# Four graph-network layers, each with residual add and layer norm

A Trainium2 kernel in Tile, and a series of changes to it. Each change is traced through the code, then its result is given.

The kernel takes 128 graphs in 32 groups of four; per group it runs four graph layers, each followed by a residual add and layer norm on the resident `x` tile. The 512-wide products use a seven-product block scheme on TensorE, while Vector, Scalar and GpSimd form block sums, norms and softmax, and sync DMAs load, store and turn tiles through DRAM scratch. `Plan` first records its calls as `Op`s (the TensorE calls of one `unit` share an `Op`) whose predecessors come from block-wise writer and reader tracking. `schedule` then adds the old tile's ops as predecessors wherever a tag's slot is reused, list-schedules all ops with estimated durations (TensorE in recorded order), and `emit` issues them in that order under `tc.manual_schedule()`. Tile gives each tile its slot at its first write.

## The reference

~~~python
import numpy as np
import jax
import jax.numpy as jnp
def _softmax(x, axis=-1):
    return jax.nn.softmax(x, axis=axis)
def _gelu(x):
    return jax.nn.gelu(x, approximate=True)
def _silu(x):
    return jax.nn.silu(x)
def _sigmoid(x):
    return jax.nn.sigmoid(x)
def _layernorm(x, axis=-1, eps=1e-5):
    m = jnp.mean(x, axis=axis, keepdims=True)
    v = jnp.var(x, axis=axis, keepdims=True)
    return (x - m) / jnp.sqrt(v + eps)
def _scatter_add(tgt, idx, src, axis=0):
    return tgt.at[idx].add(src)
def _segment_sum(src, seg, n):
    return jax.ops.segment_sum(src, seg, n)
kernel_name = 'mk_adj_resnorm_d4_adj_512_bc7d25'
def setup_inputs(seed: int = 0):
    np.random.seed(seed)
    _w = jnp.asarray
    def _rec_inputs():
        import jax
        import jax.numpy as jnp
        _gk = jax.random.key(seed)
        x = -0.0002928 + 1 * jax.random.normal(jax.random.fold_in(_gk, 1), (128, 128, 512), jnp.float32)
        _a = jax.random.bernoulli(jax.random.fold_in(_gk, 2), 0.125, (128, 128, 128))
        _a = jnp.logical_or(_a, jnp.eye(128, dtype=bool))
        _af = _a.astype(jnp.float32)
        _af = _af * jax.random.uniform(jax.random.fold_in(_gk, 3), (128, 128, 128), jnp.float32, 0.05, 1)
        adj = _af
        return x, adj
    x, adj = _rec_inputs()
    def _L0_gnn_setup():
        import jax, jax.numpy as jnp
        import numpy as np
        N = 8192
        F = 512
        C = 512
        key = jax.random.key(seed)
        k1, k2, k3 = jax.random.split(key, 3)
        X = jax.random.normal(k1, (1, N, F), dtype=jnp.float32)
        A = jax.random.uniform(k2, (1, N, N), dtype=jnp.float32)
        kernel = jax.random.normal(k3, (F, C), dtype=jnp.float32) * (1.0 / np.sqrt(F))
        bias = jnp.zeros((C,), dtype=jnp.float32)
        return {'X': X, 'A': A, 'kernel': kernel, 'bias': bias}
    _L0_gnn_all = _L0_gnn_setup()
    _L0_gnn_in = {k: v for k, v in _L0_gnn_all.items() if k in ('kernel', 'bias', )}
    del _L0_gnn_all
    def _L1_gnn_setup():
        import jax, jax.numpy as jnp
        import numpy as np
        IN_DIM = 512
        ATT_DIM = 64
        B, N = (4, 4096)
        key = jax.random.key(seed)
        k1, k2, k3, k4 = jax.random.split(key, 4)
        x = jax.random.normal(k1, (B, N, IN_DIM), dtype=jnp.float32)
        adj_matrix = (jax.random.uniform(k2, (B, N, N)) < 0.05).astype(jnp.float32)
        W_qk = jax.random.normal(k3, (2 * ATT_DIM, IN_DIM), dtype=jnp.float32) / np.sqrt(IN_DIM)
        W_v = jax.random.normal(k4, (IN_DIM, IN_DIM), dtype=jnp.float32) / np.sqrt(IN_DIM)
        return {'x': x, 'adj_matrix': adj_matrix, 'W_qk': W_qk, 'W_v': W_v}
    _L1_gnn_all = _L1_gnn_setup()
    _L1_gnn_in = {k: v for k, v in _L1_gnn_all.items() if k in ('W_qk', 'W_v', )}
    del _L1_gnn_all
    def _L2_gnn_setup():
        import jax, jax.numpy as jnp
        import numpy as np
        EPS = 1e-06
        key = jax.random.key(seed)
        k1, k2, k3 = jax.random.split(key, 3)
        B, N, F, O = (8, 4096, 512, 512)
        x = jax.random.normal(k1, (B, N, F), dtype=jnp.float32)
        adj = jax.random.uniform(k2, (B, N, N), dtype=jnp.float32)
        W = jax.random.normal(k3, (O, 2 * F), dtype=jnp.float32) * (1.0 / np.sqrt(2 * F))
        return {'x': x, 'adj': adj, 'W': W}
    _L2_gnn_all = _L2_gnn_setup()
    _L2_gnn_in = {k: v for k, v in _L2_gnn_all.items() if k in ('W', )}
    del _L2_gnn_all
    def _L3_gnn_setup():
        import jax, jax.numpy as jnp
        import numpy as np
        B, N, F_IN, F_OUT = (8, 2048, 512, 512)
        key = jax.random.key(seed)
        k1, k2, k3, k4 = jax.random.split(key, 4)
        X = jax.random.normal(k1, (B, N, F_IN), dtype=jnp.float32)
        A = jax.random.uniform(k2, (B, N, N), dtype=jnp.float32)
        bound = 1.0 / np.sqrt(F_IN)
        W = jax.random.uniform(k3, (F_IN, F_OUT), dtype=jnp.float32, minval=-bound, maxval=bound)
        b = jax.random.uniform(k4, (F_OUT,), dtype=jnp.float32, minval=-bound, maxval=bound)
        return {'X': X, 'A': A, 'W': W, 'b': b}
    _L3_gnn_all = _L3_gnn_setup()
    _L3_gnn_in = {k: v for k, v in _L3_gnn_all.items() if k in ('W', 'b', )}
    del _L3_gnn_all
    return {
        "x": x,
        "adj": adj,
        "L0_gnn_kernel": _L0_gnn_in["kernel"],
        "L0_gnn_bias": _L0_gnn_in["bias"],
        "L1_gnn_W_qk": _L1_gnn_in["W_qk"],
        "L1_gnn_W_v": _L1_gnn_in["W_v"],
        "L2_gnn_W": _L2_gnn_in["W"],
        "L3_gnn_W": _L3_gnn_in["W"],
        "L3_gnn_b": _L3_gnn_in["b"],
    }
def reference(x, adj, L0_gnn_kernel, L0_gnn_bias, L1_gnn_W_qk, L1_gnn_W_v, L2_gnn_W, L3_gnn_W, L3_gnn_b):
    import jax
    import jax.numpy as jnp
    def _L0_gnn_ref(X, A, kernel, bias):
        import jax, jax.numpy as jnp
        import numpy as np
        N = 8192
        F = 512
        C = 512
        Ah = A + jnp.eye(A.shape[-1], dtype=A.dtype)[None, :, :]
        dh = jax.lax.rsqrt(jnp.sum(Ah, axis=-1))
        An = dh[:, :, None] * Ah * dh[:, None, :]
        out = jnp.einsum('bnm,bmf,fc->bnc', An, X, kernel) + bias
        return jax.nn.relu(out)
    def _L1_gnn_ref(x, adj_matrix, W_qk, W_v):
        import jax, jax.numpy as jnp
        import numpy as np
        IN_DIM = 512
        ATT_DIM = 64
        B, N = (4, 4096)
        qk = jnp.einsum('bnd,ed->bne', x, W_qk)
        q, k = jnp.split(qk, 2, axis=-1)
        v = jnp.einsum('bnd,ed->bne', x, W_v)
        inv_scale = 1.0 / ATT_DIM ** 0.5
        scores = jnp.einsum('bnd,bmd->bnm', q, k) * inv_scale
        w = jnp.sum(scores * adj_matrix, axis=-1, keepdims=True)
        w = jax.nn.softmax(w, axis=1)
        return w * v
    def _L2_gnn_ref(x, adj, W):
        import jax, jax.numpy as jnp
        import numpy as np
        EPS = 1e-06
        deg = jnp.sum(adj, axis=-1, keepdims=True)
        agg = jnp.einsum('bij,bjf->bif', adj, x) / jnp.maximum(deg, EPS)
        cat = jnp.concatenate([x, agg], axis=2)
        out = jnp.einsum('bnf,of->bno', cat, W)
        return jax.nn.relu(out)
    def _L3_gnn_ref(X, A, W, b):
        import jax, jax.numpy as jnp
        import numpy as np
        B, N, F_IN, F_OUT = (8, 2048, 512, 512)
        A_hat = A + jnp.eye(A.shape[-1], dtype=A.dtype)
        d_inv_sqrt = A_hat.sum(axis=-1) ** (-0.5)
        L = A_hat * d_inv_sqrt[:, :, None] * d_inv_sqrt[:, None, :]
        x = X @ W + b
        return jnp.einsum('bij,bjf->bif', L, x)
    x = _layernorm(x + _L0_gnn_ref(x, adj, L0_gnn_kernel, L0_gnn_bias), axis=-1)
    x = _layernorm(x + _L1_gnn_ref(x, adj, L1_gnn_W_qk, L1_gnn_W_v), axis=-1)
    x = _layernorm(x + _L2_gnn_ref(x, adj, L2_gnn_W), axis=-1)
    x = _layernorm(x + _L3_gnn_ref(x, adj, L3_gnn_W, L3_gnn_b), axis=-1)
    return x
~~~

## The kernel

This version passes the check below.

~~~python
from contextlib import ExitStack, contextmanager
import numpy as np
import concourse.bass as bass
import concourse.tile as tile
from concourse import mybir
from concourse.masks import make_identity
from concourse._compat import with_exitstack
FP = mybir.dt.float32
AF = mybir.ActivationFunctionType
ALU = mybir.AluOpType
AX = mybir.AxisListType
P = 128
K = 32
Q = P // K
G = 4
F = 512
C = F // P
H = F // 2
ATT = 64
LN_EPS = 1e-5
DEG_EPS = 1e-6
B11, T1, B21, B22, T2, T3, T4 = range(7)
class Ref:
    def __init__(self, tile_, steps, idx, quads):
        self.tile, self.steps, self.idx, self.quads = tile_, steps, idx, quads
    def __getitem__(self, key):
        k = key if isinstance(key, tuple) else (key,)
        quads = self.quads
        if k[0] != slice(None):
            start, stop, _ = k[0].indices(P)
            quads = range(start // 32, (stop + 31) // 32)
        return Ref(self.tile, self.steps + (lambda v: v[key],), self.idx[k[1:]], quads)
    def rearrange(self, pattern, **sizes):
        left, right = (s.split()[1:] for s in pattern.replace("(", " ( ").replace(")", " ) ").split("->"))
        groups, names, inside = [], [], False
        for s in left:
            if s in "()":
                inside = s == "("
                if inside:
                    groups.append([])
            else:
                if not inside:
                    groups.append([])
                groups[-1].append(s)
        dims = {}
        for g, n in zip(groups, self.idx.shape):
            known = [sizes[s] for s in g if s in sizes]
            for s in g:
                dims[s] = sizes.get(s, n // int(np.prod(known, dtype=int)))
        names = [s for g in groups for s in g]
        order = [s for s in right if s not in "()"]
        idx = self.idx.reshape([dims[s] for s in names]).transpose([names.index(s) for s in order])
        shape, inside = [], False
        for s in right:
            if s == "(":
                inside, size = True, 1
            elif s == ")":
                inside = False
                shape.append(size)
            elif inside:
                size *= dims[s]
            else:
                shape.append(dims[s])
        return Ref(self.tile, self.steps + (lambda v: v.rearrange(pattern, **sizes),), idx.reshape(shape), self.quads)
    def to_broadcast(self, shape):
        return Ref(self.tile, self.steps + (lambda v: v.to_broadcast(shape),),
                   np.broadcast_to(self.idx, shape[1:]), self.quads)
    def real(self):
        v = self.tile.real()
        for s in self.steps:
            v = s(v)
        return v
    def blocks(self):
        return [(q, b) for b in np.unique(self.idx // 32).tolist() for q in self.quads]
class Whole(Ref):
    def __init__(self, tile_, steps=()):
        super().__init__(tile_, steps, np.zeros(1, dtype=int), range(1))
    def __getitem__(self, key):
        return Whole(self.tile, self.steps + (lambda v: v[key],))
    def rearrange(self, pattern, **sizes):
        return Whole(self.tile, self.steps + (lambda v: v.rearrange(pattern, **sizes),))
class Planned:
    def __init__(self, pool, shape, dtype, kw):
        self.args = pool, shape, dtype, kw
        self.value, self.ops, self.writer, self.readers = None, [], {}, {}
    def real(self):
        if self.value is None:
            pool, shape, dtype, kw = self.args
            self.value = pool.tile(shape, dtype, **kw)
        return self.value
class Op:
    def __init__(self, engine):
        self.engine, self.dur, self.lat, self.calls, self.preds, self.succs = engine, 0, 0, [], set(), []
        self.last, self.start, self.end = float("inf"), None, None
class Plan:
    ENGINES = ("tensor", "vector", "scalar", "gpsimd", "sync")
    HOP = 200
    def __init__(self, nc, est):
        self.nc, self.est, self.ops, self.tags, self.group, self.dram = nc, est, [], {}, None, None
        for e in self.ENGINES:
            setattr(self, e, Recorder(self, e))
    def tile(self, pool, shape, tag, name, bufs):
        t = Planned(pool, shape, FP, dict(tag=tag, name=name, bufs=bufs))
        self.tags.setdefault((id(pool), tag, bufs), []).append(t)
        if pool is self.dram:
            return Whole(t)
        return Ref(t, (), np.arange(int(np.prod(shape[1:]))).reshape(shape[1:]), range(P // 32))
    @contextmanager
    def unit(self):
        self.group = Op("tensor")
        yield
        self.close()
    def close(self):
        op, self.group = self.group, None
        self.ops.append(op)
    def record(self, engine, method, args, kw):
        op = self.group if self.group is not None and engine == "tensor" else Op(engine)
        op.calls.append((method, args, kw))
        dur, op.lat = self.est(engine, method, args, kw)
        op.dur += dur
        out = kw.get("out", args[0] if args else None)
        outs = [v for v in (out, kw.get("accum_out")) if isinstance(v, Ref)]
        ins = [v for k, v in list(enumerate(args)) + list(kw.items())
               if isinstance(v, Ref) and v is not out and k != "accum_out"]
        for v in ins:
            self.touch(op, v, False)
        for v in outs:
            self.touch(op, v, True)
        op.preds.discard(op)
        if op is not self.group:
            self.ops.append(op)
    def touch(self, op, ref, write):
        t = ref.tile
        if not t.ops or t.ops[-1] is not op:
            t.ops.append(op)
        for b in ref.blocks():
            if isinstance(ref, Whole):
                if write:
                    t.writer.setdefault(b, []).append(op)
                else:
                    op.preds.update(t.writer[b])
                continue
            w = t.writer.get(b)
            if w is not None:
                op.preds.add(w)
            if write:
                op.preds.update(t.readers.pop(b, ()))
                t.writer[b] = op
            else:
                t.readers.setdefault(b, set()).add(op)
    def schedule(self):
        number = {op: i for i, op in enumerate(self.ops)}
        for (_, tag, bufs), tiles in self.tags.items():
            used = []
            for t in sorted((t for t in tiles if t.ops), key=lambda t: number[t.ops[0]]):
                if len(used) == bufs:
                    old = used.pop(min(range(bufs), key=lambda i: number[used[i].ops[-1]]))
                    assert number[old.ops[-1]] < number[t.ops[0]], (tag, bufs)
                    for op in t.ops:
                        if op.preds.isdisjoint(t.ops):
                            op.preds.update(old.ops)
                used.append(t)
        now = 0
        for op in self.ops:
            assert all(number[p] < number[op] for p in op.preds)
            for p in op.preds:
                p.succs.append(op)
            if op.engine == "tensor":
                op.last = now
                now += op.dur
        for op in reversed(self.ops):
            due = min([s.last - self.hop(op, s) for s in op.succs], default=now)
            op.last = min(op.last, due - op.dur)
        queue = {e: [] for e in self.ENGINES}
        waiting = {op: len(op.preds) for op in self.ops}
        free = dict.fromkeys(self.ENGINES, 0)
        pe = [op for op in self.ops if op.engine == "tensor"]
        for op in self.ops:
            if not op.preds:
                queue[op.engine].append((0, number[op], op))
        done = []
        while len(done) < len(self.ops):
            best = None
            for e in self.ENGINES:
                q = queue[e]
                if e == "tensor":
                    q = [c for c in q if c[2] is pe[0]]
                if not q:
                    continue
                at = max(free[e], min(c[0] for c in q))
                pick = min((c for c in q if c[0] <= at), key=lambda c: (c[2].last, c[1]))
                for c in q:
                    if at < c[0] < at + pick[2].dur and c[2].last < at + pick[2].dur and c[2].last < pick[2].last:
                        pick, at = c, c[0]
                if best is None or at < best[0]:
                    best = at, e, pick
            at, e, pick = best
            queue[e].remove(pick)
            op = pick[2]
            op.start, op.end = at, at + op.dur
            free[e] = op.end
            if e == "tensor":
                pe.pop(0)
            done.append(op)
            for s in op.succs:
                waiting[s] -= 1
                if not waiting[s]:
                    queue[s.engine].append((max(p.end + self.hop(p, s) for p in s.preds), number[s], s))
        return done
    def hop(self, p, s):
        return p.lat if p.engine == s.engine and p.engine != "sync" else p.lat + self.HOP
    def emit(self):
        for op in self.schedule():
            for method, args, kw in op.calls:
                getattr(getattr(self.nc, op.engine), method)(
                    *[v.real() if isinstance(v, Ref) else v for v in args],
                    **{k: v.real() if isinstance(v, Ref) else v for k, v in kw.items()})
class Recorder:
    def __init__(self, plan, engine):
        self.plan, self.engine = plan, engine
    def __getattr__(self, method):
        return lambda *args, **kw: self.plan.record(self.engine, method, args, kw)
class Pool:
    def __init__(self, plan, pool, bufs):
        self.plan, self.pool, self.bufs = plan, pool, bufs
    def tile(self, shape, dtype, tag, name, bufs=None):
        return self.plan.tile(self.pool, shape, tag, name, bufs or self.bufs)
def estimate(engine, method, args, kw):
    out = args[0]
    n = out.idx.size if isinstance(out, Ref) else 0
    if engine == "tensor":
        return (max(109, 0.85 * n) if method == "transpose" else 2 * max(100, 0.833 * n + 2.5)), 100
    if method == "dma_start":
        size = max(int(np.prod(v.shape)) if isinstance(v, bass.AP) else v.idx.size * 32 * len(v.quads) for v in args)
        return max(450, 4 * size / 190) if engine == "sync" else 450, 2500
    if engine == "scalar":
        return (380 if method == "activation" else 160) + 0.83 * n, 0
    if engine == "gpsimd":
        if ALU.pow in args:
            return 400 + 150 * n, 0
        return 200 + 2.09 * n, 0
    if method in ("bn_stats", "tensor_reduce"):
        n = args[1].idx.size
    return 160 + 1.04 * n, 0
@with_exitstack
def kernel_body(
    ctx: ExitStack,
    tc: tile.TileContext,
    x: bass.AP,
    adj: bass.AP,
    w0: bass.AP,
    b0: bass.AP,
    wqkT: bass.AP,
    wvT: bass.AP,
    w2T: bass.AP,
    w3: bass.AP,
    b3: bass.AP,
    out: bass.AP,
):
    nc = Plan(tc.nc, estimate)
    B = x.shape[0]
    NT = B // G
    const = Pool(nc, ctx.enter_context(tc.tile_pool(name="const", bufs=1)), 1)
    xp = Pool(nc, ctx.enter_context(tc.tile_pool(name="xp", bufs=3)), 3)
    ap = Pool(nc, ctx.enter_context(tc.tile_pool(name="ap", bufs=2)), 2)
    tp = Pool(nc, ctx.enter_context(tc.tile_pool(name="tp", bufs=4)), 4)
    sp = Pool(nc, ctx.enter_context(tc.tile_pool(name="sp", bufs=4)), 4)
    ps_b = Pool(nc, ctx.enter_context(tc.tile_pool(name="ps_b", bufs=5, space=bass.MemoryType.PSUM)), 5)
    nc.dram = ctx.enter_context(tc.tile_pool(name="scratch", bufs=2, space=bass.MemoryType.DRAM))
    scratch = Pool(nc, nc.dram, 2)
    ps_t = Pool(nc, ctx.enter_context(tc.tile_pool(name="ps_t", bufs=3, space=bass.MemoryType.PSUM)), 3)
    ctx.enter_context(tc.manual_schedule())
    st = {}
    def load(t):
        a = ap.tile([P, G, P], FP, tag="adj", name=f"adj_{t}", bufs=2)
        nc.sync.dma_start(a, adj[t * G:(t + 1) * G].rearrange("g n m -> n g m"))
        xi = xp.tile([P, G, F], FP, tag="x", name=f"x_{t}")
        nc.sync.dma_start(xi, x[t * G:(t + 1) * G].rearrange("g n f -> n g f"))
        st["adj", t], st["x", t] = a, xi
    load(0)
    def weight(src, name, queue, turned=False):
        w = const.tile([P, 7, 2, H], FP, tag=name, name=name)
        for h in range(2):
            for j in range(2):
                s = src[:, j * H:(j + 1) * H]
                if turned:
                    s = s.rearrange("(b h c k) m -> h b k c m", b=Q, h=2, c=2)[h]
                    for b in range(Q):
                        queue.dma_start(w[b * K:(b + 1) * K, 2 * h + j], s[b])
                else:
                    queue.dma_start(w[:, 2 * h + j], s.rearrange("(h c p) m -> h p c m", h=2, c=2)[h])
        return w
    def weight_sums(w, eng):
        eng.tensor_tensor(w[:, T3], w[:, B22], w[:, T1], ALU.subtract)
        eng.tensor_tensor(w[:, T1], w[:, T1], w[:, B11], ALU.subtract)
        eng.tensor_tensor(w[:, T2], w[:, B22], w[:, T1], ALU.subtract)
        eng.tensor_tensor(w[:, T4], w[:, B21], w[:, T2], ALU.subtract)
    def broadcast_row(src, name, queue):
        r = const.tile([P, F], FP, tag=name, name=name)
        queue.dma_start(r, bass.AP(tensor=src.tensor, offset=src.offset, ap=[[0, P], [1, F]]))
        return r
    ident = const.tile([P, P], FP, tag="ident", name="ident")
    make_identity(tc.nc, ident.real())
    nhalf = const.tile([P, G], FP, tag="nhalf", name="nhalf")
    nc.vector.memset(nhalf, -0.5)
    w0_sb = weight(w0, "w0_sb", nc.scalar)
    b0_sb = broadcast_row(b0, "b0_sb", nc.scalar)
    wqk_sb = const.tile([P, C, 2 * ATT], FP, tag="wqk_sb", name="wqk_sb")
    nc.sync.dma_start(wqk_sb, wqkT.rearrange("(c p) m -> p c m", p=P))
    wv_sb = weight(wvT, "wv_sb", nc.sync)
    load(1)
    w2x_sb = weight(w2T[0:F, :], "w2x_sb", nc.sync, turned=True)
    w2a_sb = weight(w2T[F:2 * F, :], "w2a_sb", nc.sync)
    w3_sb = weight(w3, "w3_sb", nc.sync)
    b3_sb = broadcast_row(b3, "b3_sb", nc.sync)
    def per_graph(v):
        return v[:, :, None].to_broadcast([P, G, P])
    def prep_rows(t):
        a = st["adj", t]
        deg = sp.tile([P, G], FP, tag="deg", name=f"deg_{t}")
        nc.vector.tensor_reduce(deg, a, AX.X, ALU.add)
        dh = sp.tile([P, G], FP, tag="dh", name=f"dh_{t}")
        nc.vector.tensor_scalar(dh, deg, 1.0, None, ALU.add)
        d = sp.tile([P, G], FP, tag="d", name=f"d_{t}")
        nc.gpsimd.tensor_tensor(d, dh, nhalf, ALU.pow)
        dm = sp.tile([P, G], FP, tag="dm", name=f"dm_{t}")
        nc.vector.tensor_scalar(dm, deg, DEG_EPS, None, ALU.max)
        rdeg = sp.tile([P, G], FP, tag="rdeg", name=f"rdeg_{t}")
        nc.vector.reciprocal(rdeg, dm)
        ana = ap.tile([P, 2, G, P], FP, tag="ana", name=f"ana_{t}", bufs=1)
        nc.vector.tensor_tensor(ana[:, 0], a, ident[:, None, :].to_broadcast([P, G, P]), ALU.add)
        nc.vector.tensor_tensor(ana[:, 0], ana[:, 0], per_graph(d), ALU.mult)
        nc.vector.tensor_tensor(ana[:, 1], a, per_graph(rdeg), ALU.mult)
        st["ana", t], st["d", t], st["dm", t] = ana, d, dm
    def prep_tiles(t):
        st["anT", t] = ap.tile([P, G, P], FP, tag="anT", name=f"anT_{t}", bufs=3)
        st["arT", t] = ap.tile([P, G, P], FP, tag="arT", name=f"arT_{t}", bufs=2)
        return st["anT", t], st["arT", t], st.pop(("ana", t)), st["d", t]
    def prep_transpose(t):
        anT, arT, ana, d = prep_tiles(t)
        for i, done in ((0, lambda p: nc.vector.tensor_tensor(anT, p, per_graph(d), ALU.mult)),
                        (1, lambda p: nc.scalar.copy(arT, p))):
            p = ps_t.tile([P, G, P], FP, tag="pt", name=f"p_a{i}_{t}")
            with nc.unit():
                for g in range(G):
                    nc.tensor.transpose(p[:, g, :], ana[:, i, g, :], ident)
            done(p)
    def prep_turn(t):
        anT, arT, ana, d = prep_tiles(t)
        s = scratch.tile([Q, P, 2 * G, K], FP, tag="sa", name=f"sa_{t}")
        for b in range(Q):
            nc.sync.dma_start(s[b], ana[:, :, :, b * K:(b + 1) * K].rearrange("p k g j -> p (k g) j"))
        y = ap.tile([P, Q, 2 * G, K], FP, tag="ya", name=f"ya_{t}", bufs=1)
        for b in range(Q):
            nc.sync.dma_start(y[b * K:(b + 1) * K], s[b].rearrange("(a i) e j -> i a e j", i=K))
        nc.vector.transpose(anT.rearrange("p g (a i) -> p a g i", a=Q), y[:, :, 0:G, :])
        nc.vector.tensor_tensor(anT, anT, per_graph(d), ALU.mult)
        nc.vector.transpose(arT.rearrange("p g (a i) -> p a g i", a=Q), y[:, :, G:2 * G, :])
    def left(name, t):
        st[name, t] = tp.tile([P, G, C, P], FP, tag="left", name=f"{name}_{t}")
    def aggregate(name, t, g, aT):
        xin = st["x", t]
        p = ps_t.tile([P, C, P], FP, tag="pt", name=f"p_{name}_{t}_{g}")
        with nc.unit():
            for c in range(C):
                nc.tensor.matmul(p[:, c, :], xin[:, g, c * P:(c + 1) * P], aT[:, g, :], start=True, stop=True)
        nc.scalar.copy(st[name, t][:, g], p)
    def transpose_x(name, t, g):
        xin = st["x", t]
        p = ps_t.tile([P, C, P], FP, tag="pt", name=f"p_{name}_{t}_{g}")
        with nc.unit():
            for c in range(C):
                nc.tensor.transpose(p[:, c, :], xin[:, g, c * P:(c + 1) * P], ident)
        nc.scalar.copy(st[name, t][:, g], p)
    def turn_x(name, t, r):
        z = st["x", t].rearrange("p (q r) f -> p q r f", r=2)[:, :, r]
        s = scratch.tile([Q, P, 2, P], FP, tag="sx", name=f"{name}s_{t}_{r}")
        for q in range(2):
            nc.sync.dma_start(s[:, :, q].rearrange("b n f -> n b f"), z[:, q].rearrange("p (b f) -> p b f", b=Q))
        y = tp.tile([P, Q, 2, P], FP, tag="y", name=f"{name}y_{t}_{r}", bufs=2)
        for b in range(Q):
            nc.sync.dma_start(y[b * K:(b + 1) * K], s[b].rearrange("(a i) q f -> i a q f", i=K))
        for q in range(2):
            nc.vector.transpose(st[name, t][:, 2 * q + r].rearrange("p c (a i) -> p a c i", a=Q),
                                y[:, :, q].rearrange("p a (c j) -> p a c j", c=C))
    def left_sums(name, t, eng=nc.gpsimd):
        a = st[name, t].rearrange("p (q r) (h c) n -> p q r h c n", r=2, h=2)
        a11, a12, a21, a22 = a[:, :, 0, 0], a[:, :, 0, 1], a[:, :, 1, 0], a[:, :, 1, 1]
        s1, s2, s3, s4 = (tp.tile([P, 2, 2, P], FP, tag=f"s{i}", name=f"{name}s{i}_{t}", bufs=3) for i in (1, 2, 3, 4))
        eng.tensor_tensor(s1, a21, a22, ALU.add)
        eng.tensor_tensor(s2, s1, a11, ALU.subtract)
        eng.tensor_tensor(s3, a11, a21, ALU.subtract)
        eng.tensor_tensor(s4, a12, s2, ALU.subtract)
        st[name, t] = {B11: a11, B21: a12, B22: s4, T4: a22, T1: s1, T2: s2, T3: s3}
    tails = []
    def finish_tails():
        while tails:
            tails.pop(0)()
    def project(name, t, parts, first, c11, fin, hooks=None, after=lambda: None, early=True):
        hooks = hooks or {}
        def region():
            return ps_b.tile([P, 2, H], FP, tag="pb", name=f"p_{name}_{t}")
        def product(p, k, fresh):
            with nc.unit():
                for q in range(2):
                    for i, (left_, w) in enumerate(parts):
                        for c in range(2):
                            nc.tensor.matmul(p[:, q, :], left_[k][:, q, c, :], w[:, k, c, :],
                                             start=(fresh and q == 0 and i == 0 and c == 0),
                                             stop=(i == len(parts) - 1 and c == 1), skip_group_check=True)
            for f in hooks.get(k, ()):
                f()
        def block(tag):
            return tp.tile([P, 2, H], FP, tag=tag, name=f"{tag}_{name}_{t}", bufs=1 if tag in ("u5", "sb") else 2)
        g, q, v = region(), None, None
        product(g, B11, True)
        sa, sb = first(g, block)
        finish_tails()
        if early:
            product(g, B21, False)
            c11(g, block)
        q = region()
        product(q, T1, True)
        u5 = block("u5")
        nc.vector.tensor_tensor(u5, q, sb, ALU.add)
        if not early:
            product(g, B21, False)
            c11(g, block)
        v = region()
        product(v, T2, True)
        u2 = block("u2")
        nc.vector.tensor_tensor(u2, v, sb, ALU.add)
        product(q, B22, False)
        nc.vector.tensor_tensor(u2, q, u2, ALU.add)
        fin(0, 1, u2)
        norm_stats(name, t, 0)
        product(v, T3, False)
        nc.vector.tensor_tensor(u5, v, u5, ALU.add)
        fin(1, 1, u5)
        def tail():
            product(v, T4, False)
            nc.vector.tensor_tensor(sa, v, sa, ALU.add)
            fin(1, 0, sa)
            norm_stats(name, t, 1)
            after()
        tails.append(tail)
    def half(z, r, h):
        return z.rearrange("p (q r) f -> p q r f", r=2)[:, :, r, h * H:(h + 1) * H]
    def copy_first(p, block):
        s = block("s")
        nc.scalar.copy(s, p)
        return s, s
    def norm_stats(name, t, r):
        z = st["x", t]
        mv = sp.tile([P, 2, 2], FP, tag="mv", name=f"mv{name}_{t}_{r}")
        for q in range(2):
            s = sp.tile([P, 6], FP, tag="bn", name=f"bn{name}_{t}_{r}_{q}")
            nc.vector.bn_stats(s, z[:, 2 * q + r, :])
            nc.vector.bn_aggr(mv[:, q, :], s)
        rstd = sp.tile([P, 2], FP, tag="rstd", name=f"rstd{name}_{t}_{r}")
        mr = sp.tile([P, 2], FP, tag="mr", name=f"mr{name}_{t}_{r}")
        nmr = sp.tile([P, 2], FP, tag="nmr", name=f"nmr{name}_{t}_{r}")
        nc.gpsimd.tensor_scalar(rstd, mv[:, :, 1], LN_EPS, None, ALU.add)
        nc.gpsimd.tensor_tensor(rstd, rstd, nhalf[:, 0:2], ALU.pow)
        nc.gpsimd.tensor_tensor(mr, mv[:, :, 0], rstd, ALU.mult)
        nc.scalar.mul(nmr, mr, -1.0)
        for q in range(2):
            zg = z[:, 2 * q + r, :]
            nc.scalar.activation(zg, zg, AF.Identity, bias=nmr[:, q:q + 1], scale=rstd[:, q:q + 1])
    def l0_agg(t, eng=nc.gpsimd):
        left("agg0", t)
        for g in range(G):
            aggregate("agg0", t, g, st["anT", t])
        left_sums("agg0", t, eng)
    def relu_add(t):
        def fin(r, h, blk):
            z = half(st["x", t], r, h)
            nc.vector.scalar_tensor_tensor(z, blk, 0.0, z, ALU.max, ALU.add)
        return fin
    def bias(h):
        return b0_sb[:, None, h * H:(h + 1) * H].to_broadcast([P, 2, H])
    def l0_out(t, hooks=None):
        fin = relu_add(t)
        def first(p, block):
            sa, sb = copy_first(p, block)[0], block("sb")
            nc.gpsimd.tensor_tensor(sb, sa, bias(1), ALU.add)
            nc.gpsimd.tensor_tensor(sa, sa, bias(0), ALU.add)
            return sa, sb
        def c11(p, block):
            c = block("u2")
            nc.vector.tensor_tensor(c, p, bias(0), ALU.add)
            fin(0, 0, c)
        project("o0", t, [(st.pop(("agg0", t)), w0_sb)], first, c11, fin, hooks)
    def l1_xT(t):
        left("xT1", t)
        for g in (0, 2, 1, 3):
            transpose_x("xT1", t, g)
    def l1_qk(t):
        xT = st.pop(("x1T", t))
        p = ps_t.tile([P, G, 2 * ATT], FP, tag="pt", name=f"p_qk_{t}")
        with nc.unit():
            for g in range(G):
                for c in range(C):
                    nc.tensor.matmul(p[:, g, :], xT[:, g, c, :], wqk_sb[:, c, :], start=(c == 0), stop=(c == C - 1))
        kd = tp.tile([P, G, ATT + 1], FP, tag="kd", name=f"kd_{t}", bufs=1)
        nc.scalar.copy(kd[:, :, 0:ATT], p[:, :, ATT:2 * ATT])
        nc.scalar.copy(kd[:, :, ATT], st["d", t])
        qs = tp.tile([P, G, ATT], FP, tag="qs", name=f"qs_{t}", bufs=1)
        nc.scalar.mul(qs, p[:, :, 0:ATT], 1.0 / ATT ** 0.5)
        st["qk", t] = qs, kd
    def l1_scores(t):
        qs, kd = st.pop(("qk", t))
        d, dm = st["d", t], st["dm", t]
        p = ps_t.tile([P, G, ATT + 1], FP, tag="pt", name=f"p_sc_{t}")
        with nc.unit():
            for g in range(G):
                nc.tensor.matmul(p[:, g, :], st["arT", t][:, g, :], kd[:, g, :], start=True, stop=True)
        w = sp.tile([P, G], FP, tag="w", name=f"w_{t}")
        scr = tp.tile([P, G, ATT], FP, tag="scr", name=f"scr_{t}", bufs=1)
        nc.vector.tensor_tensor(scr, p[:, :, 0:ATT], qs, ALU.mult)
        nc.vector.tensor_reduce(w, scr, AX.X, ALU.add)
        nc.vector.tensor_tensor(w, w, dm, ALU.mult)
        rs = sp.tile([P, G], FP, tag="rs", name=f"rs_{t}")
        nc.vector.tensor_tensor(rs, p[:, :, ATT], dm, ALU.mult)
        nc.vector.tensor_tensor(rs, rs, d, ALU.add)
        nc.vector.tensor_tensor(rs, rs, d, ALU.mult)
        st["w", t], st["rs", t] = w, rs
    def l1_softmax(t):
        p = ps_t.tile([P, P], FP, tag="pt", name=f"p_w_{t}")
        nc.tensor.transpose(p[:G, :], st.pop(("w", t)), ident)
        mx = sp.tile([G, 1], FP, tag="mx", name=f"mx_{t}")
        nc.vector.tensor_reduce(mx, p[:G, :], AX.X, ALU.max)
        nmx = sp.tile([G, 1], FP, tag="nmx", name=f"nmx_{t}")
        nc.vector.tensor_scalar(nmx, mx, -1.0, None, ALU.mult)
        e = sp.tile([G, P], FP, tag="e", name=f"e_{t}", bufs=2)
        ssum = sp.tile([G, 1], FP, tag="ssum", name=f"ssum_{t}")
        nc.scalar.activation(e, p[:G, :], AF.Exp, bias=nmx, scale=1.0, accum_out=ssum)
        rsum = sp.tile([G, 1], FP, tag="rsum", name=f"rsum_{t}")
        nc.vector.reciprocal(rsum, ssum)
        nc.vector.tensor_scalar(e, e, rsum, None, ALU.mult)
        st["e", t] = e
    def l1_weights(t):
        p = ps_t.tile([P, P], FP, tag="pt", name=f"p_ws_{t}")
        nc.tensor.transpose(p[:, :G], st.pop(("e", t)), ident[:G, :G])
        ws = sp.tile([P, G], FP, tag="ws", name=f"ws_{t}")
        nc.vector.tensor_copy(ws, p[:, :G])
        st["ws", t] = ws
    def l1_out(t, hooks=None):
        z = st["x", t]
        def fin(r, h, blk):
            for q in range(2):
                g = 2 * q + r
                zg = z[:, g, h * H:(h + 1) * H]
                nc.vector.scalar_tensor_tensor(zg, blk[:, q, :], st["ws", t][:, g:g + 1], zg, ALU.mult, ALU.add)
        project("v", t, [(st.pop(("xT1", t)), wv_sb)], copy_first, lambda p, b: fin(0, 0, p), fin, hooks,
                early=False)
    def l2_turn(t):
        left("xT2", t)
        for r in range(2):
            turn_x("xT2", t, r)
        left_sums("xT2", t)
    def l2_agg(t):
        left("agg2", t)
        for g in (0, 2, 1, 3):
            aggregate("agg2", t, g, st["arT", t])
        left_sums("agg2", t)
    def l2_out(t, hooks=None):
        fin = relu_add(t)
        project("o2", t, [(st.pop(("xT2", t)), w2x_sb), (st.pop(("agg2", t)), w2a_sb)],
                copy_first, lambda p, b: fin(0, 0, p), fin, hooks)
    def l3_agg(t):
        left("agg3", t)
        for g in (0, 2, 1, 3):
            aggregate("agg3", t, g, st["anT", t])
        left_sums("agg3", t)
    def l3_bias(t):
        z = st["x", t]
        for g in range(G):
            nc.vector.scalar_tensor_tensor(z[:, g, :], b3_sb, st["rs", t][:, g:g + 1], z[:, g, :],
                                           ALU.mult, ALU.add)
    def l3_out(t, hooks=None):
        def fin(r, h, blk):
            z = half(st["x", t], r, h)
            nc.vector.tensor_tensor(z, blk, z, ALU.add)
        project("o3", t, [(st.pop(("agg3", t)), w3_sb)], copy_first, lambda p, b: fin(0, 0, p), fin, hooks,
                after=lambda: store(t))
    def store(t):
        nc.sync.dma_start(out[t * G:(t + 1) * G].rearrange("g n f -> n g f"), st["x", t])
        for k in [k for k in st if k[1] == t]:
            del st[k]
    prep_rows(0)
    prep_transpose(0)
    weight_sums(w0_sb, nc.gpsimd)
    l0_agg(0, nc.vector)
    for t in range(NT + 1):
        a, b = t < NT, t >= 1
        more = t + 1 < NT
        u = t - 1
        def scores_in():
            l1_xT(t)
            st["x1T", t] = st["xT1", t]
            left_sums("xT1", t)
        if a:
            l0_out(t)
        if more:
            if b:
                load(t + 1)
            prep_rows(t + 1)
            if b:
                prep_turn(t + 1)
        if not b:
            weight_sums(wv_sb, nc.vector)
            for w in (w2x_sb, w2a_sb, w3_sb):
                weight_sums(w, nc.gpsimd)
        if a and b:
            l2_out(u, {T2: [scores_in], B22: [lambda: l1_qk(t)], T3: [lambda: l1_scores(t)],
                       T4: [lambda: l1_softmax(t)]})
        elif b:
            l2_out(u)
        else:
            finish_tails()
            scores_in()
            l1_qk(t)
            l1_scores(t)
            l1_softmax(t)
            prep_transpose(t + 1)
        if more:
            l0_agg(t + 1)
        finish_tails()
        if a:
            l1_out(t, {T1: [lambda: l1_weights(t)], T3: [lambda: l3_agg(u)] if b else []})
        elif b:
            l3_agg(u)
        if b:
            l3_bias(u)
            l3_out(u)
        else:
            finish_tails()
        if a:
            l2_turn(t)
            l2_agg(t)
    finish_tails()
    nc.emit()
def kernel(**inputs):
    import numpy as np
    import concourse.bacc as bacc
    from concourse.bass_utils import run_bass_kernel_spmd
    layouts = [
        ("x", lambda v: v),
        ("adj", lambda v: v),
        ("L0_gnn_kernel", lambda v: v),
        ("L0_gnn_bias", lambda v: v),
        ("L1_gnn_W_qk", lambda v: v.T),
        ("L1_gnn_W_v", lambda v: v.T),
        ("L2_gnn_W", lambda v: v.T),
        ("L3_gnn_W", lambda v: v),
        ("L3_gnn_b", lambda v: v),
    ]
    nc = bacc.Bacc("TRN2", target_bir_lowering=False, num_devices=1)
    arrays, args = {}, []
    for name, lay in layouts:
        a = np.ascontiguousarray(lay(np.asarray(inputs[name])))
        arrays[f"in_{name}_dram"] = a
        args.append(nc.dram_tensor(f"in_{name}_dram", a.shape, mybir.dt.from_np(a.dtype), kind="ExternalInput").ap())
    shape = inputs["x"].shape
    args.append(nc.dram_tensor("out_0_dram", shape, FP, kind="ExternalOutput").ap())
    with tile.TileContext(nc) as tc:
        kernel_body(tc, *args)
    r = run_bass_kernel_spmd(nc, [arrays], core_ids=[0])
    return r.results[0]["out_0_dram"]
~~~

## The check

Each version is built for the chip and then run in the instruction-level simulator with its race detector on. The run must end, and the outputs must be finite and agree with the reference within bounds. A version can fail by a data race (a PSUM bank conflict among them), a semaphore race, a deadlock, NaN or inf, wrong values, a read of memory that it has not written, or a refusal by the build. The simulator fills memory that was never written with NaN and refuses most reads of bytes that still belong to an earlier tile. Tile gives a tile its slot at its first write; tiles of one tag take their slots in the order in which the code first writes them, while other ready work may be reordered; a deadlock over slots is found when the kernel is built.

## Change 1, to the kernel above

~~~diff
--- before.py
+++ after.py
@@ -134,12 +134,6 @@
         if not t.ops or t.ops[-1] is not op:
             t.ops.append(op)
         for b in ref.blocks():
-            if isinstance(ref, Whole):
-                if write:
-                    t.writer.setdefault(b, []).append(op)
-                else:
-                    op.preds.update(t.writer[b])
-                continue
             w = t.writer.get(b)
             if w is not None:
                 op.preds.add(w)
~~~

The change deletes the `Whole` branch in `Plan.touch`, so the scratch tiles `sa` and `sx` go through the common writer and reader tracking as one block. Two things are to be checked: whether every read of `s[b]` is still planned after all the DMAs that write the bytes it reads, and whether the slot dependencies added in `schedule` still cover every write of a reused scratch tile.

`Whole` is built with `np.zeros(1, dtype=int)` and `range(1)`, and its slices stay `Whole`, so `blocks()` gives the single block (0, 0) for any part of a scratch tile. In `prep_turn` the `Q` = 4 writes come first. Each after the first finds the previous one through `t.writer.get(b)`, takes it as predecessor and replaces it. The four reads find the fourth write and, through it, the other three. In `turn_x` the two writes over `q` chain too, and the reads hang on the second. Every read of `s[b]` is planned after all DMAs that fill it.

In `schedule` the test is `op.preds.isdisjoint(t.ops)`. Only the first write of a scratch tile passes it, since the later writes and the reads hold a predecessor in their own tile. That write receives all of `old.ops`, eight ops for `sa` and six for `sx`; the rest follow it through the chain. `waiting[s]` reaches zero only when every predecessor is in `done`, so a reused slot's old accesses are emitted first.

Verdict: it passes the check.

Result: the version passed the check.

## Change 2, to the kernel above

~~~diff
--- before.py
+++ after.py
@@ -230,9 +230,10 @@
     n = out.idx.size if isinstance(out, Ref) else 0
     if engine == "tensor":
         return (max(109, 0.85 * n) if method == "transpose" else 2 * max(100, 0.833 * n + 2.5)), 100
+    if engine == "sync":
+        return 450, 5000
     if method == "dma_start":
-        size = max(int(np.prod(v.shape)) if isinstance(v, bass.AP) else v.idx.size * 32 * len(v.quads) for v in args)
-        return max(450, 4 * size / 190) if engine == "sync" else 450, 2500
+        return 450, 8000
     if engine == "scalar":
         return (380 if method == "activation" else 160) + 0.83 * n, 0
     if engine == "gpsimd":
@@ -261,7 +262,7 @@
     B = x.shape[0]
     NT = B // G
     const = Pool(nc, ctx.enter_context(tc.tile_pool(name="const", bufs=1)), 1)
-    xp = Pool(nc, ctx.enter_context(tc.tile_pool(name="xp", bufs=3)), 3)
+    xp = Pool(nc, ctx.enter_context(tc.tile_pool(name="xp", bufs=4)), 4)
     ap = Pool(nc, ctx.enter_context(tc.tile_pool(name="ap", bufs=2)), 2)
     tp = Pool(nc, ctx.enter_context(tc.tile_pool(name="tp", bufs=4)), 4)
     sp = Pool(nc, ctx.enter_context(tc.tile_pool(name="sp", bufs=4)), 4)
~~~

The change gives every DMA in `estimate` a fixed duration and a longer latency, and raises pool `xp` from three buffers to four. Two things are to be checked: whether the order `schedule` emits under the new estimates keeps every slot's earlier accesses ahead of its next tile, and whether the fourth `x` tile fits in SBUF beside the other pools.

`estimate` supplies only `op.dur` and `op.lat`. Predecessors come from `touch` and from the slot loop in `schedule`, which works on `number`, the recorded order. An op enters a queue only when `waiting[s]` is zero, so new durations permute ready ops but never place a tile's write ahead of `old.ops`. With four `x` slots the loop keeps four tiles in `used`; the order holds.

An `x` tile is 4 × 512 × 4 bytes = 8 KiB per partition, so `xp` grows from 24 to 32 KiB. `const` holds five weights of 14 KiB, `wqk_sb`, `b0_sb` and `b3_sb` at 2 KiB, and `ident`: 76.5 KiB. `ap` holds `adj` 4, `ana` 4, `anT` 6, `arT` 4 and `ya` 4: 22 KiB.

The Trainium skill's SBUF page leaves 208 KiB per partition after the DMA scratch, so under 77.5 KiB remain. `tp` needs 32 for `left`, 8 for `y`, 24 for `s1` to `s4`, 12 for the blocks and 3 for `kd`, `qs` and `scr`: 79 KiB. `tp` has no room.

Verdict: the build refuses it.

Result: the version was refused by the build.

~~~text
ValueError: Not enough space for pool "tp" with 79.03125 kb per partition, max_allocated=0 in MemoryType.SB. There was 77.3125 kb per partition left
  Pool allocated at kernel.py:267
  line 669, in kernel: kernel_body(tc, *args)
~~~

## Change 3, on top of change 1

~~~diff
--- before.py
+++ after.py
@@ -150,9 +150,7 @@
                 if len(used) == bufs:
                     old = used.pop(min(range(bufs), key=lambda i: number[used[i].ops[-1]]))
                     assert number[old.ops[-1]] < number[t.ops[0]], (tag, bufs)
-                    for op in t.ops:
-                        if op.preds.isdisjoint(t.ops):
-                            op.preds.update(old.ops)
+                    t.ops[0].preds.update(old.ops)
                 used.append(t)
         now = 0
         for op in self.ops:
@@ -342,8 +340,7 @@
     def prep_turn(t):
         anT, arT, ana, d = prep_tiles(t)
         s = scratch.tile([Q, P, 2 * G, K], FP, tag="sa", name=f"sa_{t}")
-        for b in range(Q):
-            nc.sync.dma_start(s[b], ana[:, :, :, b * K:(b + 1) * K].rearrange("p k g j -> p (k g) j"))
+        nc.sync.dma_start(s.rearrange("b n e j -> n e b j"), ana.rearrange("p k g (b j) -> p (k g) b j", b=Q))
         y = ap.tile([P, Q, 2 * G, K], FP, tag="ya", name=f"ya_{t}", bufs=1)
         for b in range(Q):
             nc.sync.dma_start(y[b * K:(b + 1) * K], s[b].rearrange("(a i) e j -> i a e j", i=K))
@@ -369,8 +366,7 @@
     def turn_x(name, t, r):
         z = st["x", t].rearrange("p (q r) f -> p q r f", r=2)[:, :, r]
         s = scratch.tile([Q, P, 2, P], FP, tag="sx", name=f"{name}s_{t}_{r}")
-        for q in range(2):
-            nc.sync.dma_start(s[:, :, q].rearrange("b n f -> n b f"), z[:, q].rearrange("p (b f) -> p b f", b=Q))
+        nc.sync.dma_start(s.rearrange("b n q f -> n q b f"), z.rearrange("p q (b f) -> p q b f", b=Q))
         y = tp.tile([P, Q, 2, P], FP, tag="y", name=f"{name}y_{t}_{r}", bufs=2)
         for b in range(Q):
             nc.sync.dma_start(y[b * K:(b + 1) * K], s[b].rearrange("(a i) q f -> i a q f", i=K))
~~~

The change attaches slot-reuse predecessors to `t.ops[0]` alone and merges the scratch-writing DMAs of `prep_turn` and `turn_x` into one each. Two things are to be checked: whether every write of a reused tile, such as the four into `y`, is emitted after the old tile's last access, and whether each merged DMA's two access patterns match and can be built.

Each of the four DMAs into `y` writes its own quadrant, so only the first, `t.ops[0]`, carries `old.ops`. The same gap is met sooner at `ana`, `bufs=1`, since `y` is first reused in `l2_turn(1)`. For `ana`, `ops[0]` is the add into `ana[:, 0]`; the multiply into `ana[:, 1]` writes other blocks and needs only `a` and `rdeg`.

Sync serves the smallest `last`. For t = 2, `adj` stands behind 33.4 µs of loads and lands by 37.5 µs, so its multiply is planned near 39 µs. On PE, `prep_transpose(1)` follows `l0_out(0)`, a layer norm, `l1_qk(0)`, `l1_scores(0)` and `l1_softmax(0)`, near 42 µs by `estimate`. Vector gets the multiply first, and it waits for the one slot. The t = 1 tile keeps that slot until its transposes; they stand behind the transpose of `w`; `w` comes from Vector ops behind the multiply.

The merged patterns agree, `[128, 8, 4, 32]` for `sa` and `[128, 2, 4, 128]` for `sx`, partitions in dim 0 on the SBUF side. They leave the circle closed.

Verdict: it deadlocks.

Result: the version deadlocked.

~~~text
DeadlockException: Deadlock detected!
Tile ana_2_355 (needed by I-356, InstTensorTensor from kernel.py::207) is waiting for a slot of tag 'ana' of pool 'ap' (bufs=1); all of that tag's slots are held by ana_1_164.
If the tiles on a line above must be live at the same time, raise bufs= for their tag or give some of them another tag.
  line 657, in kernel: with tile.TileContext(nc) as tc:
~~~

## Change 4, to the kernel above

~~~diff
--- before.py
+++ after.py
@@ -411,7 +411,7 @@
             for f in hooks.get(k, ()):
                 f()
         def block(tag):
-            return tp.tile([P, 2, H], FP, tag=tag, name=f"{tag}_{name}_{t}", bufs=1 if tag in ("u5", "sb") else 2)
+            return tp.tile([P, 2, H], FP, tag=tag, name=f"{tag}_{name}_{t}", bufs=2)
         g, q, v = region(), None, None
         product(g, B11, True)
         sa, sb = first(g, block)
@@ -487,7 +487,7 @@
             nc.gpsimd.tensor_tensor(sa, sa, bias(0), ALU.add)
             return sa, sb
         def c11(p, block):
-            c = block("u2")
+            c = block("sb")
             nc.vector.tensor_tensor(c, p, bias(0), ALU.add)
             fin(0, 0, c)
         project("o0", t, [(st.pop(("agg0", t)), w0_sb)], first, c11, fin, hooks)
~~~

The change gives every tag made by `block` two buffers and makes `c11` of `l0_out` take its tile from tag `sb` instead of `u2`. Two things are to be checked: whether `c` occupies a different slot from the live `sb` until `u5` and `u2` have read it, and whether the added `u5` and `sb` buffers fit in SBUF.

In `l0_out`, `first` makes `sb`, then `c11` makes `c` before `u5` and `u2` have read `sb`. No other projection uses the tag, because `copy_first` returns `s, s`. The tag's tiles are thus recorded as `sb`, `c`, `sb`, `c`, with two slots. At the next group's `sb`, the `min` over last ops picks the old `c`, whose `fin(0, 0, c)` is recorded before the `u2` add. The next `c` then takes the old `sb`. A `c` never shares a slot with the `sb` of its own group.

A block tile is 2 × 256 × 4 bytes = 2 KiB per partition. Second buffers for `u5` and `sb` raise `tp` from 79 to 83 KiB. `const` takes 76.5 KiB (five 14 KiB weights, three 2 KiB tiles, `ident`), `xp` 24 and `ap` 22. Together that is about 205.6 KiB of the 208 KiB that the Trainium skill's SBUF page leaves usable, so 2.4 KiB remain.

`sp` needs seventeen tags of four 32-byte slots, 2.1 KiB, and two 512-byte `e` buffers: just over 3 KiB. `sp` does not fit.

Verdict: the build refuses it.

Result: the version was refused by the build.

~~~text
ValueError: Not enough space for pool "sp" with 3.125 kb per partition, max_allocated=0 in MemoryType.SB. There was 2.28125 kb per partition left
  Pool allocated at kernel.py:267
  line 668, in kernel: kernel_body(tc, *args)
~~~

## Change 5, to the kernel above

~~~diff
--- before.py
+++ after.py
@@ -327,7 +327,7 @@
         nc.vector.tensor_scalar(dm, deg, DEG_EPS, None, ALU.max)
         rdeg = sp.tile([P, G], FP, tag="rdeg", name=f"rdeg_{t}")
         nc.vector.reciprocal(rdeg, dm)
-        ana = ap.tile([P, 2, G, P], FP, tag="ana", name=f"ana_{t}", bufs=1)
+        ana = tp.tile([P, 2, G, P], FP, tag="y", name=f"ana_{t}", bufs=3)
         nc.vector.tensor_tensor(ana[:, 0], a, ident[:, None, :].to_broadcast([P, G, P]), ALU.add)
         nc.vector.tensor_tensor(ana[:, 0], ana[:, 0], per_graph(d), ALU.mult)
         nc.vector.tensor_tensor(ana[:, 1], a, per_graph(rdeg), ALU.mult)
@@ -350,7 +350,7 @@
         s = scratch.tile([Q, P, 2 * G, K], FP, tag="sa", name=f"sa_{t}")
         for b in range(Q):
             nc.sync.dma_start(s[b], ana[:, :, :, b * K:(b + 1) * K].rearrange("p k g j -> p (k g) j"))
-        y = ap.tile([P, Q, 2 * G, K], FP, tag="ya", name=f"ya_{t}", bufs=1)
+        y = tp.tile([P, Q, 2 * G, K], FP, tag="y", name=f"ya_{t}", bufs=3)
         for b in range(Q):
             nc.sync.dma_start(y[b * K:(b + 1) * K], s[b].rearrange("(a i) e j -> i a e j", i=K))
         nc.vector.transpose(anT.rearrange("p g (a i) -> p a g i", a=Q), y[:, :, 0:G, :])
~~~

The change moves `ana` and `ya` from pool `ap` to pool `tp` under tag `y` with `bufs=3`, while `turn_x` keeps tag `y` with `bufs=2`. Two things are to be checked: whether `Plan.tags`, keyed by pool, tag and `bufs`, describes the slots Tile really gives tag `y`, and whether each `ana`, `ya` and `turn_x` tile finds a slot whose old accesses are emitted earlier.

`Plan.tile` files tiles under `(id(pool), tag, bufs)`. The tiles `ana` and `ya` go under `tp`, `y`, 3, and the `y` of `turn_x` under `tp`, `y`, 2. `schedule` therefore plans two unrelated slot lists, five slots in all. Tile sees one pool and one tag, and a tag shares a single set of `bufs` slots. The key describes no layout that Tile can build.

Inside each list the reuse is ordered: every tile that reuses a slot takes `old.ops` from one older tile of the same list. Across the lists no slot dependency is added, so five planned tiles could be live on fewer real slots. That second fault is not reached, because the conflict appears as soon as both counts are requested.

`Planned.real` calls `pool.tile(shape, dtype, **kw)` when `emit` issues an op on the tile. `prep_rows(0)` comes first, since `l0_agg(0)` and hence all of `x` after it depend on `ana`; it declares `y` with 3. The first `turn_x`, in `l2_turn(0)`, then declares `y` in the same pool with 2. The tag has two contradictory counts, and the build refuses it.

Verdict: the build refuses it.

Result: the version was refused by the build.

~~~text
AssertionError: In a pool, same tags must have the same bufs, align_bytes and offset, but bufs 2 != 3 or align_bytes 32 != 32 or offset None != None for y
  line 643, in kernel_body: nc.emit()
  line 216, in emit: *[v.real() if isinstance(v, Ref) else v for v in args],
  line 69, in real: v = self.tile.real()
  line 89, in real: self.value = pool.tile(shape, dtype, **kw)
~~~

## Change 6, on top of change 1

~~~diff
--- before.py
+++ after.py
@@ -150,9 +150,7 @@
                 if len(used) == bufs:
                     old = used.pop(min(range(bufs), key=lambda i: number[used[i].ops[-1]]))
                     assert number[old.ops[-1]] < number[t.ops[0]], (tag, bufs)
-                    for op in t.ops:
-                        if op.preds.isdisjoint(t.ops):
-                            op.preds.update(old.ops)
+                    t.ops[0].preds.update(old.ops)
                 used.append(t)
         now = 0
         for op in self.ops:
@@ -369,8 +367,7 @@
     def turn_x(name, t, r):
         z = st["x", t].rearrange("p (q r) f -> p q r f", r=2)[:, :, r]
         s = scratch.tile([Q, P, 2, P], FP, tag="sx", name=f"{name}s_{t}_{r}")
-        for q in range(2):
-            nc.sync.dma_start(s[:, :, q].rearrange("b n f -> n b f"), z[:, q].rearrange("p (b f) -> p b f", b=Q))
+        nc.sync.dma_start(s.rearrange("b n q f -> n q b f"), z.rearrange("p q (b f) -> p q b f", b=Q))
         y = tp.tile([P, Q, 2, P], FP, tag="y", name=f"{name}y_{t}_{r}", bufs=2)
         for b in range(Q):
             nc.sync.dma_start(y[b * K:(b + 1) * K], s[b].rearrange("(a i) q f -> i a q f", i=K))
~~~

The change attaches slot-reuse predecessors to `t.ops[0]` alone and merges the two scratch-writing DMAs of `turn_x` into one. Two things are to be checked: whether the later ops of a reused tile, such as the DMAs into `y` and `ya`, are emitted after all of `old.ops`, and whether the merged DMA's four-dimensional access patterns match and can be built.

`y[b * K:(b + 1) * K]` spans one quadrant per DMA, for `y` and `ya` alike, so DMAs two to four have no predecessor in their tile and lose `old.ops`. Those tags are first reused in `l2_turn(1)` and `prep_turn(3)`. `ana`, with `bufs=1`, has the same gap earlier: `ops[0]` is the add into `ana[:, 0]`, while the multiply into `ana[:, 1]` touches other blocks and needs only `a` and `rdeg`.

For t = 2 `adj` may load once `prep_rows(0)` is done. By `last` it stands before `w3_sb`, behind at most 33.4 µs of transfers, and lands by 37.5 µs; the multiply is planned by about 39 µs. `prep_transpose(1)` comes near 42 µs, since PE keeps recorded order and `l1_softmax(0)` stands before it. The multiply is emitted first and waits for the slot; the slot waits for those transposes; they wait behind the transpose of `w`; `w` is computed by Vector ops queued behind the multiply. The circle is closed.

The merged `turn_x` DMA has `[128, 2, 4, 128]` on both sides, partitions in dim 0 of `z`. It does not touch this circle.

Verdict: it deadlocks.

Result: the version deadlocked.

~~~text
DeadlockException: Deadlock detected!
Tile ana_2_323 (needed by I-324, InstTensorTensor from kernel.py::207) is waiting for a slot of tag 'ana' of pool 'ap' (bufs=1); all of that tag's slots are held by ana_1_164.
If the tiles on a line above must be live at the same time, raise bufs= for their tag or give some of them another tag.
  line 658, in kernel: with tile.TileContext(nc) as tc:
~~~
